# A change to a kernel

A Trainium2 kernel in raw Bass. Each change is traced through the code before it is run; then its result is given, and at the end why.

## The inputs

From the reference program:

~~~python
kernel_name = 'mk_gnn_ffn_d4_gnn_r8_4c58d2'
~~~

The reference program's inputs, by name, type and shape:

~~~text
x: float32 [6250, 256]
src: int32 [100000]
dst: int32 [100000]
edge_attr_64: float32 [100000, 64]
node_vec1: float32 [6250, 1]
L0_gnn_ln_gamma: float32 [256]
L0_gnn_ln_beta: float32 [256]
L0_gnn_Wq: float32 [256, 256]
L0_gnn_bq: float32 [256]
L0_gnn_Wk: float32 [256, 256]
L0_gnn_bk: float32 [256]
L0_gnn_Wv: float32 [256, 256]
L0_gnn_bv: float32 [256]
L0_gnn_Wskip: float32 [256, 256]
L0_gnn_bskip: float32 [256]
L0_ffn_gamma: float32 [256]
L0_ffn_beta: float32 [256]
L0_ffn_Wr: float32 [256, 8]
L0_ffn_br: float32 [8]
L0_ffn_W1: float32 [8, 256, 512]
L0_ffn_b1: float32 [8, 512]
L0_ffn_W2: float32 [8, 512, 256]
L0_ffn_b2: float32 [8, 256]
L1_gnn_w0: float32 [256, 256]
L1_gnn_w1: float32 [256, 256]
L1_ffn_W_gat: float32 [256, 16]
L1_ffn_att_src: float32 [4, 4]
L1_ffn_att_dst: float32 [4, 4]
L1_ffn_b_gat: float32 [16]
L1_ffn_ln_gamma: float32 [16]
L1_ffn_ln_beta: float32 [16]
L1_ffn_W1: float32 [4, 256, 512]
L1_ffn_b1: float32 [4, 512]
L1_ffn_W2: float32 [4, 512, 256]
L1_ffn_b2: float32 [4, 256]
L1_ffn_edge_index: int32 [2, 131072]
L2_gnn_W_self: float32 [256, 256]
L2_gnn_W_func: float32 [256, 256]
L2_gnn_W_att: float32 [1, 576]
L2_ffn_router_w: float32 [8, 256]
L2_ffn_w1: float32 [8, 256, 256]
L2_ffn_b1: float32 [8, 256]
L2_ffn_w2: float32 [8, 256, 256]
L2_ffn_b2: float32 [8, 256]
L3_gnn_weight: float32 [256, 256]
L3_gnn_attn_l: float32 [4, 64]
L3_gnn_attn_r: float32 [4, 64]
L3_ffn_gate_w: float32 [256, 8]
L3_ffn_gate_b: float32 [8]
L3_ffn_w1: float32 [8, 256, 1024]
L3_ffn_b1: float32 [8, 1024]
L3_ffn_w2: float32 [8, 1024, 256]
L3_ffn_b2: float32 [8, 256]
~~~

## The kernel

This version passes the check below. Parts that the changes do not touch are left out, as marked.

~~~python
from contextlib import ExitStack
import concourse.bass as bass
from concourse import mybir
F32 = mybir.dt.float32
BF16 = mybir.dt.bfloat16
I32 = mybir.dt.int32
U32 = mybir.dt.uint32
ALU = mybir.AluOpType
ACT = mybir.ActivationFunctionType
AX = mybir.AxisListType
ds = bass.ds
P = 128
N = 6250
D = 256
DC = D // P
T = -(-N // P)
LAST = N - (T - 1) * P
Q = 4
# ... lines 19 to 25 left out
    def sb(self, name, shape, dt=F32):
        return self.ctx.enter_context(self.nc.sbuf_tensor(f"{self.name}_{name}", shape, dt))
    def ps(self, name, shape, dt=F32):
        return self.ctx.enter_context(self.nc.psum_tensor(f"{self.name}_{name}", shape, dt))
# ... lines 30 to 49 left out
def steps(eng, n, stages, lead=4, tail=0, unroll=2, in_order=False):
    total = n + max(lag for lag, _ in stages)
    if not in_order:
        stages = sorted(stages, key=lambda s: -s[0])
    def emit(s, slot, peeled):
        turns = [fn(s - lag, (slot - lag) % unroll) for lag, fn in stages if not peeled or 0 <= s - lag < n]
        turns = [t for t in turns if t is not None]
        while turns:
            turns = [t for t in turns if next(t, turns) is not turns]
    rounds = max(0, (n - lead - tail) // unroll)
    for s in range(min(lead, total)):
        emit(s, s % unroll, True)
    if rounds:
        with eng.Fori(0, rounds) as i:
            for k in range(unroll):
                emit(i * unroll + (lead + k), (lead + k) % unroll, False)
    for s in range(lead + unroll * rounds, total):
        emit(s, s % unroll, True)
def fixed(q):
    return isinstance(q, int)
def wait_free(eng, sem, count, q, need=1):
    if not fixed(q) or count >= need:
        eng.wait_ge(sem, count)
# ... lines 73 to 107 left out
        sb = lambda n, s, dt: ctx.enter_context(nc.sbuf_tensor(f"{name}_{n}", s, dt))
        self.src = sb("src", [P, self.tiles], I32)
# ... lines 110 to 112 left out
def sort_edges(nc, core, L, src_d, dst_d, attr_d=None, watt_d=None):
    C, CC, TE = L.cols, L.chunk, L.tiles
    assert C % CC == 0 and L.edges % 2 == 0
    full, rest = L.edges // C, L.edges % C
    with Phase(nc, f"sort_{L.name}") as ph:
        src = ph.sb("src", [P, C], I32)
# ... lines 119 to 121 left out
        far = ph.sb("far", [P, C])
# ... lines 123 to 125 left out
        rows = ph.sb("rows", [P, C], I32)
# ... lines 127 to 147 left out
        listed, filled, d, placed, tot, colsum, colend, blksum, slots, nothing, staged, stored, attr_in, ewd = [
            ph.sem(n) for n in ("listed", "filled", "dve", "placed", "tot", "colsum", "colend", "blksum", "slots",
                                "nothing", "staged", "stored", "attr_in", "attr_done")]
# ... lines 151 to 163 left out
        with nc.Block() as block:
            @block.sync
            def _(sp):
# ... lines 167 to 185 left out
                sp.dma_start(fill[:].rearrange("p t k -> p (t k)"),
                             L.dram.rearrange("(p t) k -> p (t k)", p=P)).then_inc(slots, 16)
            @block.vector
            def _(dve):
                n = [0]
                def done(ins):
                    n[0] += 1
                    ins.then_inc(d, 1)
# ... lines 194 to 285 left out
                dve.tensor_copy(rows[:], rl[:]).then_inc(tot, 1)
                dve.wait_ge(slots, 17)
                dve.tensor_copy(L.src[:], fill[:, :, 0])
                dve.tensor_copy(L.dst[:], fillf[:, :, 1])
                if L.extra is not None:
                    dve.tensor_copy(L.extra[:], fillf[:, :, 2])
            @block.tensor
            def _(pe):
# ... lines 294 to 300 left out
                for k in range(nblk):
                    ins = pe.matmul(blk[:, k, 0:bw], core.ones[0:T, 0:1], cmp[:, k * bw:(k + 1) * bw],
                                    start=True, stop=True)
                ins.then_inc(blksum, 1)
            @block.scalar
            def _(act):
                act.wait_ge(tot, 4)
                def stage(q, par):
                    wait_free(act, freed[par], (q - par) * (8 * Q), q)
                    w = min(Q, C - Q * q) if fixed(q) else Q
                    act.copy(stage_rec[:, par, 0:4 * w], rec[:, ds(q * Q, w), :].rearrange("p c k -> p (c k)"))
                    act.copy(stage_row[:, par, 0:w], rows[:, ds(q * Q, w)]).then_inc(staged, 1)
                steps(act, cols_q, [(0, stage)], tail=1)
            @block.gpsimd
            def _(pool):
                pool.iota(slot_i[:], pattern=[[1, TE]], base=0, channel_multiplier=0).then_inc(slots, 1)
                pool.wait_ge(placed, 16)
                bound = pool.to_reg(P * TE - 1)
                def store(q, par):
# ... lines 320 to 322 left out
                    for j in range(w):
                        pool.indirect_dma_start(
                            L.dram, bass.IndirectOffsetOnAxis(ap=stage_row[:, par, j:j + 1], axis=0),
                            stage_rec[:, par, 4 * j:4 * j + 4], None,
                            bounds_check=bound, oob_is_err=False).then_inc(freed[par], 16)
                steps(pool, cols_q, [(0, store)], tail=1)
class Own:
# ... lines 330 to 334 left out
    def mark(self, ins):
        self.k += 1
        ins.then_inc(self.sem, 1)
# ... lines 338 to 340 left out
    def then(self, ins):
        self.mark(ins)
        self.eng.wait_ge(self.sem, self.first + self.k)
def copy_f(dve, out, in_):
    return dve.tensor_scalar(out, in_, 1.0, None, ALU.mult)
def rows_of(table, t, a=0, b=None):
    return table[ds(t * P, P), a:(table.shape[1] if b is None else b)]
def statistics(nc, core, inp, name):
    with Phase(nc, name) as ph:
        st = ph.sb("st", [P, T, 6])
# ... lines 351 to 355 left out
        with nc.Block() as block:
            @block.vector
            def _(dve):
                with dve.Fori(0, T) as t:
                    dve.bn_stats(st[:, ds(t, 1), :].rearrange("p o d -> p (o d)"),
# ... lines 361 to 363 left out
                o.then(dve.tensor_tensor(half[:], st[:, :, 1], st[:, :, 4], ALU.subtract))
                o.then(dve.tensor_scalar(half[:], half[:], 0.5, None, ALU.mult))
                o.then(dve.tensor_tensor(half[:], half[:], half[:], ALU.mult))
                o.then(dve.tensor_tensor(mean[:], st[:, :, 1], st[:, :, 4], ALU.add))
                o.then(dve.tensor_scalar(mean[:], mean[:], 0.5, None, ALU.mult))
                o.then(dve.tensor_tensor(ve[:], st[:, :, 2], st[:, :, 5], ALU.add))
# ... lines 370 to 384 left out
def normalize(nc, core, out, name, add=True):
    with Phase(nc, name) as ph:
        z_ready = ph.sem("z_ready")
        with nc.Block() as block:
            @block.scalar
            def _(act):
                def scale(t, par):
                    act.activation(out[:, ds(t, 1), :].rearrange("p o d -> p (o d)"),
                                   core.x[:, ds(t, 1), :].rearrange("p o d -> p (o d)"), ACT.Identity,
                                   bias=core.nmean[:, ds(t, 1)], scale=core.rstd[:, ds(t, 1)]).then_inc(z_ready, 1)
                steps(act, T, [(0, scale)])
            if add:
                @block.vector
                def _(dve):
# ... lines 399 to 402 left out
                    steps(dve, T, [(0, add_z)])
def load_transposed(nc, core, parts, name):
    with Phase(nc, name) as ph:
        raw = ph.sb("raw", [P, 2 * len(parts), D])
        tp = ph.ps("tp", [P, 2, 512])
        got, turned, copied = [ph.sem(n) for n in ("got", "turned", "copied")]
# ... lines 409 to 412 left out
        with nc.Block() as block:
            @block.sync
            def _(sp):
                for k, dst, w, r0, n in pieces:
                    sp.dma_start(raw[0:n, k, :], w[r0:r0 + n, :]).then_inc(got, 16)
            @block.tensor
            def _(pe):
                pe.wait_ge(got, 16 * len(pieces))
# ... lines 421 to 429 left out
            def _(act):
                i = 0
                for k, dst, w, r0, n in pieces:
                    for c in range(DC):
                        act.wait_ge(turned, i + 1)
                        act.copy(dst[:, c, r0:r0 + n], tp[:, i % 2, 0:n]).then_inc(copied, 1)
                        i += 1
def project(nc, core, name, inp, nout, w_loads, w_sb=None, bias_loads=(), affine=None, add_to_x=False,
            stores=(), keep_z=None, to_sbuf=(), att=(), att_loads=()):
    with Phase(nc, name) as ph:
        W = w_sb if w_sb is not None else ph.sb("w", [P, DC, nout])
# ... lines 441 to 445 left out
        ztp = ph.ps("ztp", [P, 2, 512])
        op = ph.ps("op", [P, 2, banks, 512])
        bias = ph.sb("bias", [P, nout]) if bias_loads else None
        gb = ph.sb("gb", [P, 2, D]) if affine else None
        attw = ph.sb("attw", [P, len(att), D]) if att else None
        prod = ph.sb("prod", [P, 2, D]) if att else None
        (loaded, z_raw, aff, z_ready, turned, zt_ready, out_done, evac, own_att, sbuf_done, xadd) = [
            ph.sem(n) for n in ("loaded", "z_raw", "affine", "z_ready", "turned", "zt_ready", "out_done", "evac",
                                "own_att", "sbuf_done", "xadd")]
        st = [ph.sem("stored0"), ph.sem("stored1")]
# ... lines 456 to 458 left out
        with nc.Block() as block:
            @block.sync
            def _(sp):
                def ld(dst, src):
                    sp.dma_start(dst, src).then_inc(loaded, 16)
# ... lines 464 to 466 left out
                for c0, v in bias_loads:
                    ld(bias[:, c0:c0 + v.shape[0]], v.rearrange("(o n) -> o n", o=1).to_broadcast([P, v.shape[0]]))
# ... lines 469 to 473 left out
                def store(t, par):
# ... lines 475 to 477 left out
                    for table, what, a, b, c0 in stores:
                        if isinstance(what, str):
                            src = zs[:, par, a:b] if what == "z" else osb[:, par, a:b]
                        else:
                            src = what[:, ds(t, 1), a:b].rearrange("p o d -> p (o d)")
                        sp.dma_start(rows_of(table, t, c0, c0 + b - a), src).then_inc(st[par], 16)
                if stores:
                    steps(sp, T, [(0, store)])
                    sp.wait_ge(st[0], per_store * ((T + 1) // 2))
                    sp.wait_ge(st[1], per_store * (T // 2))
            @block.scalar
            def _(act):
                def scale(t, par):
# ... lines 491 to 493 left out
                    if any(isinstance(s[1], str) and s[1] == "z" for s in stores):
                        wait_free(act, st[par], (t - par) * (per_store // 2), t)
                    act.activation(zs[:, par, :], inp[:, ds(t, 1), :].rearrange("p o d -> p (o d)"), ACT.Identity,
                                   bias=core.nmean[:, ds(t, 1)], scale=core.rstd[:, ds(t, 1)]).then_inc(z_raw, 1)
                def copy_t(t, par):
                    act.wait_ge(turned, t + 1)
                    wait_free(act, out_done, t - 1, t)
                    act.copy(zt[:, par].rearrange("p c k -> p (c k)"), ztp[:, par, 0:DC * P]).then_inc(zt_ready, 1)
                def to_sb(t, par):
                    act.wait_ge(evac, t + 1)
                    for k, (dst, c0) in enumerate(to_sbuf):
                        ins = act.copy(dst[:, ds(t, 1), :].rearrange("p o d -> p (o d)"),
                                       osb[:, par, c0:c0 + dst.shape[2]])
                    ins.then_inc(sbuf_done, 1)
                stages = [(0, scale), (1, copy_t)]
                if to_sbuf:
                    stages.append((2, to_sb))
                steps(act, T, stages)
            @block.tensor
            def _(pe):
                pe.wait_ge(loaded, 16 * n_loads[0])
                def turn(t, par):
                    pe.wait_ge(zsem, (t + 1) * zper)
                    wait_free(pe, zt_ready, t - 1, t)
                    for c in range(DC):
                        ins = pe.transpose(ztp[:, par, c * P:(c + 1) * P], zs[:, par, c * P:(c + 1) * P],
                                           core.ident[:])
                    ins.then_inc(turned, 1)
                def multiply(t, par):
                    pe.wait_ge(zt_ready, t + 1)
                    wait_free(pe, evac, t - 1, t)
                    for b in range(banks):
                        for c in range(DC):
                            ins = pe.matmul(op[:, par, b, 0:bw], zt[:, par, c, :], W[:, c, b * bw:(b + 1) * bw],
                                            start=(c == 0), stop=(c == DC - 1))
                    ins.then_inc(out_done, 1)
                steps(pe, T, [(0, turn), (1, multiply)])
            @block.vector
            def _(dve):
# ... lines 533 to 536 left out
                def finish_z(t, par):
# ... lines 538 to 542 left out
                    ins = None
                    zq = zs[:, par, :].unsqueeze(1)
                    if add_to_x:
                        ins = dve.tensor_tensor(core.x[:, ds(t, 1), :], core.x[:, ds(t, 1), :], zq, ALU.add)
                    if keep_z is not None:
                        ins = copy_f(dve, keep_z[:, ds(t, 1), :], zq)
                    if ins is not None:
                        ins.then_inc(xadd, 1)
                def evacuate(t, par):
                    dve.wait_ge(out_done, t + 1)
                    if stores:
                        wait_free(dve, st[par], (t - par) * (per_store // 2), t)
                    if to_sbuf:
                        wait_free(dve, sbuf_done, t - 1, t)
                    src = op[:, par, :, 0:bw]
                    dst = osb[:, par, :].rearrange("p (b w) -> p b w", b=banks)
                    if bias is not None:
                        dve.tensor_tensor(dst, src, bias[:].rearrange("p (b w) -> p b w", b=banks),
                                          ALU.add).then_inc(evac, 1)
                    else:
                        dve.tensor_copy(dst, src).then_inc(evac, 1)
                    if att:
                        oa.at(t)
                        dve.wait_ge(evac, t + 1)
                        for k, (dst, c0, heads, width) in enumerate(att):
                            wait_free(dve, own_att, oa.first + (2 * k - 2), t, 1)
                            a = prod[:, k % 2, 0:heads * width]
                            oa.then(dve.tensor_tensor(a, osb[:, par, c0:c0 + heads * width],
                                                      attw[:, k, 0:heads * width], ALU.mult))
                            oa.mark(dve.tensor_reduce(dst[:, ds(t, 1), :].rearrange("p o d -> p (o d)"),
# ... lines 573 to 578 stand in the diff
                                bounds_check=bound, oob_is_err=False).then_inc(sem, 16)
def blocks_of(nc, engine, L, q):
    _, vals = nc.values_load_multi_w_load_instructions(L.block[0:1, ds(q * Q, Q)], engines=(engine,),
                                                       min_val=0, max_val=T - 1,
                                                       skip_runtime_bounds_check_because="made below T on chip")
    return vals
def edge_max(nc, core, L, name, heads, table, width, val, best, queries=None, extra=None, kept=None):
    H, W, dot = heads, width, queries is not None
    with Phase(nc, name) as ph:
        ix = ph.sb("ix", [P, G4, Q], I32)
        rows = ph.sb("rows", [P, G4, Q, W])
        parts = ph.sb("parts", [P, 2, P], BF16)
        rem = ph.sb("rem", [P, 2, Q * H])
        far = ph.sb("far", [P, G4, Q, P], BF16)
# ... lines 593 to 595 left out
        ptp = ph.ps("ptp", [P, P], BF16)
        mx = ph.ps("mx", [P, 4, 512])
        (made, ix_ready, taken, val_own, val_ready, parts_own, far_ready, pt_turned, pt_ready, mx_done, top_own,
         upd_own, s_ready, st_turned, st_ready, q_done, prod_own) = [ph.sem(n) for n in (
             "made", "ix_ready", "taken", "val_own", "val_ready", "parts_own", "far_ready", "pt_turned", "pt_ready",
# ... lines 601 to 612 stand in the diff
            @block.gpsimd
            def _(pool):
                pool.memset(minus_far[:], -FAR).then_inc(made, 1)
                pool.memset(sel[:], 0.0).then_inc(made, 1)
                for k in range(3):
                    pool.wait_ge(made, k + 2)
                    pool.affine_select(out=sel[:], in_=sel[:], compare_op=ALU.not_equal, fill=1.0,
                                       base=-k * Q * H, pattern=[[-1, Q * H], [0, P]],
                                       channel_multiplier=1).then_inc(made, 1)
                bound = pool.to_reg(N - 1)
                def gather(q, slot):
# ... lines 624 to 640 stand in the diff
                    act.copy(pt[:, slot % 2, :], ptp[:]).then_inc(pt_ready, 1)
# ... lines 642 to 659 stand in the diff
                    pe.wait_ge(st_ready, q + 1)
                    wait_free(pe, prod_own, q, q)
                    for j in range(Q):
                        ins = pe.matmul(qe[:, j, :], st[:, slot % 2, j, :],
                                        queries[:, ds(b[j], 1), :].rearrange("p o d -> p (o d)"),
                                        start=True, stop=True)
                    ins.then_inc(q_done, 1)
                def turn_parts(q, slot):
                    pe.wait_ge(parts_own, (q + 1) * 5)
                    wait_free(pe, pt_ready, q, q)
                    pe.transpose(ptp[:], parts[:, slot % 2, :],
                                 core.ident_b[:]).then_inc(pt_turned, 1)
                def spread(q, slot):
                    pe.wait_ge(pt_ready, q + 1)
                    pe.wait_ge(far_ready, q + 1)
                    for j in range(Q):
                        if H == 1:
                            out = mx[:, slot % 2, j * P:(j + 1) * P]
                            if j == 0:
                                wait_free(pe, top_own, q - 1, q)
# ... lines 680 to 721 stand in the diff
                    op.at(q)
                    v = val[:, ds(q * Q, Q), :]
                    sh = lambda ap: ap.rearrange("p (q h) -> p q h", h=H)
                    hi, mid, lo = (sh(parts[:, slot % 2, k * Q * H:(k + 1) * Q * H]) for k in range(3))
                    r = sh(rem[:, slot % 2, :])
                    wait_free(dve, pt_turned, q - 1, q)
                    op.mark(copy_f(dve, hi, v))
# ... lines 729 to 740 left out
                def update(q, slot):
                    b = blocks_of(nc, mybir.EngineType.DVE, L, q)
# ... lines 743 to 749 left out
                    for j in range(Q + (H > 1)):
# ... lines 751 to 755 left out
                        k = j - (H > 1)
                        if k >= 0:
                            dve.wait_ge(top_own, q + 1 if H == 1 else q * Q + (k + 1))
                            wait_free(dve, upd_own, q * Q + k, q)
# ... lines 760 to 767 stand in the diff
    HA = H * (2 if slope is not None else 1)
    R = W + H
# ... lines 770 to 776 stand in the diff
        got = [ph.gathered_sem(k) for k in range(G4)]
        if H:
            st = ph.sb("st", [P, 2, Q, P])
            wr = ph.sb("weighted", [P, 2, Q, R])
            e = ph.sb("e", [P, 2, Q, HA])
            stp = ph.ps("stp", [P, 2, Q, P])
            mep = ph.ps("mep", [P, 2, 512])
            st_turned, st_ready, me_done, e_own, ex_ready = [ph.sem(n) for n in (
                "st_turned", "st_ready", "me_done", "e_own", "ex_ready")]
            e_per = 5 if slope is not None else 1
        n = L.quads
        with nc.Block() as block:
            if kept is None:
                @block.gpsimd
                def _(pool):
                    bound = pool.to_reg(N - 1)
                    def gather(q, slot):
                        if H:
                            wait_free(pool, rows_used, q - (G4 - 1), q)
                        else:
# ... lines 797 to 809 stand in the diff
                    act.copy(st[:, slot % 2], stp[:, slot % 2]).then_inc(st_ready, 1)
                def expo(q, slot):
                    act.wait_ge(e_own, (q + 1) * e_per)
                    wait_free(act, out_done, (q - 1) * Q, q)
                    act.activation(wr[:, slot % 2, :, W:R], e[:, slot % 2, :, 0:H], ACT.Exp,
                                   scale=scale).then_inc(ex_ready, 1)
                stages = [(0, index)] * (kept is None)
# ... lines 817 to 823 stand in the diff
                    pe.wait_ge(s_ready, q + 1)
                    wait_free(pe, st_ready, q - 1, q)
                    for j in range(Q):
                        ins = pe.transpose(stp[:, slot % 2, j, :], s4[:, slot, j, :], core.ident[:])
                    ins.then_inc(st_turned, 1)
                def maxima(q, slot):
                    b = blocks_of(nc, mybir.EngineType.PE, L, q)
                    pe.wait_ge(st_ready, q + 1)
                    wait_free(pe, e_own, (q - 1) * e_per, q)
                    for j in range(Q):
                        ins = pe.matmul(mep[:, slot % 2, j * HA:(j + 1) * HA], st[:, slot % 2, j, :],
                                        ma[:, ds(b[j], 1), :].rearrange("p o d -> p (o d)"), start=True, stop=True)
                    ins.then_inc(me_done, 1)
                def collect(q, slot):
                    if H:
# ... lines 839 to 860 stand in the diff
                    yield
                    dve.wait_ge(me_done, q + 1)
                    wait_free(dve, ex_ready, q - 1, q)
                    oe.at(q)
# ... lines 865 to 879 left out
                                                         op0=ALU.mult, op1=ALU.max))
                        yield
                        oe.wait()
                        oe.mark(dve.tensor_tensor(mx, sc, mx, ALU.subtract))
# ... lines 884 to 891 stand in the diff
                    c = W // H
                    by_head = lambda ap: ap.rearrange("p q (h c) -> p q h c", h=H)
                    dve.tensor_tensor(by_head(r[:, :, 0:W]), by_head(src), bc(r[:, :, W:R], 3, [P, Q, H, c]),
                                      ALU.mult).then_inc(rows_used, 1)
                def add(q, slot):
                    b = blocks_of(nc, mybir.EngineType.DVE, L, q)
                    for j in range(Q):
                        dve.wait_ge(out_done, q * Q + (j + 1))
                        wait_free(dve, acc_own, q * Q + j, q)
                        a = acc[:, ds(b[j], 1), :]
# ... lines 902 to 910 stand in the diff
        tb = ph.sb("tb", [P, 2, table.shape[1]]) if table is not None else None
        v = ph.sb("v", [P, 2, D])
        den = ph.sb("den", [P, T, 2 * heads]) if heads else None
        has = ph.sb("has", [P, T, 2]) if select else None
        got = [ph.sem("got0"), ph.sem("got1")]
        own, pre = ph.sem("own"), ph.sem("pre")
        per = 1 + 2 * (heads > 0) + 2 * select
        with nc.Block() as block:
            if table is not None:
                @block.sync
                def _(sp):
                    def load(t, par):
                        wait_free(sp, own, (t - 1) * per, t)
                        sp.dma_start(tb[:, par, :], rows_of(table, t)).then_inc(got[par], 16)
                    steps(sp, T, [(0, load)])
            @block.vector
            def _(dve):
# ... lines 928 to 936 left out
                def tile(t, par):
# ... lines 938 to 940 left out
                    if heads:
# ... lines 942 to 946 left out
                        dve.wait_ge(got[par], (t - par) * 8 + 16)
# ... lines 948 to 956 left out
                steps(dve, T, [(0, tile)])
class Core:
    def __init__(self, nc, ctx):
        sb = lambda n, s, dt=F32: ctx.enter_context(nc.sbuf_tensor(n, s, dt))
# ... lines 961 to 966 left out
        self.ident_b = sb("ident_b", [P, P], BF16)
        self.ident4_b = sb("ident4_b", [P, 4, P], BF16)
# ... lines 969 to 971 left out
def load_x(nc, core, x):
    with Phase(nc, "load_x") as ph:
        zeroed, got = ph.sem("zeroed"), ph.sem("got")
        with nc.Block() as block:
# ... lines 976 to 979 left out
            def _(sp):
                sp.dma_start(core.x[:, 0:T - 1, :], x[0:(T - 1) * P, :].rearrange("(t p) d -> p t d", p=P)).then_inc(got, 16)
                sp.wait_ge(zeroed, 1)
                sp.dma_start(core.x[0:LAST, T - 1, :], x[(T - 1) * P:N, :]).then_inc(got, 16)
                sp.wait_ge(got, 32)
# ... lines 985 to 1000 left out
def layer0_gnn(nc, core, main, w):
# ... lines 1002 to 1004 left out
    with ExitStack() as ctx:
        sb = lambda n, s, dt=F32: ctx.enter_context(nc.sbuf_tensor(n, s, dt))
        best = sb("l0_best", [P, T, 4])
        score = sb("l0_score", [P, main.tiles, 4])
        acc = sb("l0_acc", [P, T, D + 4])
        queries = acc[:, :, 0:D]
        with nc.sbuf_tensor("l0_z", [P, T, D], F32) as z:
# ... lines 1012 to 1022 left out
        edge_max(nc, core, main, "l0_max", 4, keys, D, score, best, queries=queries)
        fill(nc, "l0_fill_acc", [(acc[:], 0.0)])
        edge_sum(nc, core, main, "l0_sum", acc, D, table=values, heads=4, val=score, ma=best, scale=0.125)
        finish_gnn(nc, core, "l0_finish", acc, 4, table=skip)
# ... lines 1027 to 1032 left out
        sb = lambda n, s, dt=F32: ctx.enter_context(nc.sbuf_tensor(f"{name}_{n}", s, dt))
# ... lines 1034 to 1037 left out
def route(nc, core, R, logits, mode, capacity=None):
    E, K, runs = R.E, R.K, R.runs
    with Phase(nc, f"{R.name}_route") as ph:
# ... lines 1041 to 1043 left out
        both = ph.sb("both", [P, T, E])
# ... lines 1045 to 1062 left out
        pre = ph.ps("pre", [P, T * E])
        totp = ph.ps("totp", [P, T * E])
# ... lines 1065 to 1168 left out
def dispatch(nc, core, R, z, sorted_rows):
    K, total = R.K, R.runs * S2
    with Phase(nc, f"{R.name}_put") as ph:
        zero = ph.sb("zero", [P, 2 * D])
        rows = ph.sb("rows", [P, G4, D])
        ix = ph.sb("ix", [P, G4, K], I32)
        zeroed, cleared, staged, taken = [ph.sem(n) for n in ("zeroed", "cleared", "staged", "taken")]
        put = [ph.gathered_sem(k) for k in range(G4)]
        with nc.Block() as block:
# ... lines 1178 to 1188 left out
            def _(act):
                def stage(t, slot):
                    wait_free(act, put[slot], (t - slot) * (16 * K // G4), t)
                    act.copy(ix[:, slot, :], R.put[:, ds(t, 1), :].rearrange("p o k -> p (o k)"))
                    act.copy(rows[:, slot, :], z[:, ds(t, 1), :].rearrange("p o d -> p (o d)")).then_inc(staged, 1)
                steps(act, T, [(0, stage)], unroll=G4)
            @block.gpsimd
            def _(pool):
                pool.wait_ge(cleared, 16)
                bound = pool.to_reg(total - 1)
# ... lines 1199 to 1207 left out
def experts(nc, core, R, sorted_rows, results, w1, b1, w2, b2, act_fn):
    E, _, HID = w1.shape
    HC = HID // P
    runs = R.runs
    with Phase(nc, f"{R.name}_ffn") as ph:
# ... lines 1213 to 1229 left out
        with nc.Block() as block:
# ... lines 1231 to 1259 left out
            def _(pe):
# ... lines 1261 to 1263 left out
                def turn(q, par):
                    pe.wait_ge(x_in[par], (q - par) * 8 + 16)
                    wait_free(pe, xt_ready, q - 1, q)
                    for h in range(2):
                        for c in range(DC):
                            ins = pe.transpose(xtp[:, par, c, h * P:(h + 1) * P], xs[:, par, h, c * P:(c + 1) * P],
                                               core.ident[:])
                    ins.then_inc(turned, 1)
                def up(q, par):
                    pe.wait_ge(xt_ready, q + 1)
                    pe.wait_ge(w1_in[par], (q - par) * 8 + 16)
                    for k in range(HC):
# ... lines 1276 to 1279 left out
                        for c in range(DC):
                            ins = pe.matmul(hp[:, k % 4, 0:S2], w1b[:, par, c, k * P:(k + 1) * P], xt[:, par, c, :],
                                            start=(c == 0), stop=(c == DC - 1))
                        ins.then_inc(h_done, 1)
                def down(q, par):
# ... lines 1285 to 1287 left out
                    for h in range(2):
                        for k in range(HC):
                            ins = pe.matmul(yp[:, par, h, :], ht[:, par, k, h * P:(h + 1) * P], w2b[:, par, k, :],
                                            start=(k == 0), stop=(k == HC - 1))
                    ins.then_inc(y_done, 1)
                steps(pe, runs, [(0, turn), (1, up), (2, down)])
            @block.scalar
            def _(act):
                act.wait_ge(b_turned, 1)
                act.copy(b1t[:], hp[:, 0, 0:E * HC]).then_inc(b_ready, 1)
                act.wait_ge(b_ready, 1)
                def activate(q, par):
# ... lines 1300 to 1302 left out
                    for k in range(HC):
                        act.wait_ge(h_done, q * HC + (k + 1))
                        act.activation(ht[:, par, k, :], hp[:, k % 4, 0:S2], act_fn,
                                       bias=b1t[:, ds(e * HC + k, 1)]).then_inc(ht_ready, 1)
# ... lines 1307 to 1319 left out
def combine(nc, core, R, results, products=None):
# ... lines 1321 to 1323 left out
    with Phase(nc, f"{R.name}_take") as ph:
        rows = ph.sb("rows", [P, G4, K, D])
        ix = ph.sb("ix", [P, G4, K], I32)
# ... lines 1327 to 1330 left out
        got = [ph.gathered_sem(k) for k in range(G4)]
        with nc.Block() as block:
            @block.scalar
            def _(act):
                def stage(t, slot):
                    wait_free(act, got[slot], (t - slot) * (16 * K // G4), t)
                    act.copy(ix[:, slot, :], R.take[:, ds(t, 1), :].rearrange("p o k -> p (o k)")).then_inc(staged, 1)
                steps(act, T, [(0, stage)], unroll=G4)
            @block.gpsimd
            def _(pool):
                bound = pool.to_reg(total - 1)
                def gather(t, slot):
# ... lines 1343 to 1345 left out
                    for k in range(K):
                        pool.indirect_dma_start(rows[:, slot, k, :], None, results,
                                                bass.IndirectOffsetOnAxis(ap=ix[:, slot, k:k + 1], axis=0),
                                                bounds_check=bound, oob_is_err=False).then_inc(got[slot], 16)
                steps(pool, T, [(0, gather)], unroll=G4)
            @block.vector
            def _(dve):
                o = Own(dve, own, K)
                def add(t, slot):
                    dve.wait_ge(got[slot], (t - slot) * (16 * K // G4) + 16 * K)
# ... lines 1356 to 1384 left out
def mixture(nc, core, name, logits, mode, k, z, w1, b1, w2, b2, act_fn, capacity=None):
    with ExitStack() as ctx:
        R = Routing(nc, ctx, name, w1.shape[0], k)
# ... lines 1388 to 1392 left out
        combine(nc, core, R, results, products=z if capacity is not None else None)
def layer0_ffn(nc, core, w):
    with ExitStack() as ctx:
        sb = lambda n, s, dt=F32: ctx.enter_context(nc.sbuf_tensor(n, s, dt))
# ... lines 1397 to 1404 left out
def layer1_gnn(nc, core, back, w):
    feats = nc.dram_tensor("l1_feats", [T * P, D], F32).ap()
    with nc.sbuf_tensor("l1_acc", [P, T, D], F32) as acc:
# ... lines 1408 to 1412 left out
def layer2_ffn(nc, core, w):
    with ExitStack() as ctx:
        sb = lambda n, s, dt=F32: ctx.enter_context(nc.sbuf_tensor(n, s, dt))
        z = sb("m2_z", [P, T, D])
        logits = sb("m2_logits", [P, T, 8])
        wr = sb("m2_router", [P, DC, 8])
# ... lines 1419 to 1426 left out
        sb = lambda n, s, dt=F32: ctx.enter_context(nc.sbuf_tensor(n, s, dt))
# ... lines 1428 to 1433 left out
def gat_self(nc, core, acc, ma, own_rows):
    H, C = 4, 4
# ... lines 1436 to 1457 left out
def gat_scores(nc, core, acc, scores, w):
    H, C = 4, 4
# ... lines 1460 to 1511 left out
def layer1_ffn(nc, core, gat, w):
    HE = 16
    table = nc.dram_tensor("gat_table", [T * P, 4 + HE], F32).ap()
    with ExitStack() as ctx:
        sb = lambda n, s, dt=F32: ctx.enter_context(nc.sbuf_tensor(n, s, dt))
# ... lines 1517 to 1522 left out
        with nc.sbuf_tensor("gat_kept", [P, gat.tiles, 4 + HE], F32) as kept:
# ... lines 1524 to 1534 left out
        with nc.sbuf_tensor("gat_z", [P, T, D], F32) as z:
# ... lines 1536 to 1549 left out
        sb = lambda n, s, dt=F32: ctx.enter_context(nc.sbuf_tensor(n, s, dt))
# ... lines 1551 to 1553 left out
        score = sb("l2_score", [P, main.tiles, 1])
# ... lines 1555 to 1567 left out
def layer3_gnn(nc, core, src_d, dst_d, w):
    H, C = 4, D // 4
    table = nc.dram_tensor("l3_table", [T * P, D + 4], F32).ap()
    left = nc.dram_tensor("l3_left", [T * P, 4], F32).ap()
    with ExitStack() as ctx:
        sb = lambda n, s, dt=F32: ctx.enter_context(nc.sbuf_tensor(n, s, dt))
# ... lines 1574 to 1581 left out
        with Phase(nc, "l3_mix") as ph:
            idx = ph.sb("idx", [P, T, 2], I32)
            ix = ph.sb("ix", [P, G4, 2], I32)
            rows = ph.sb("rows", [P, G4, D + 4])
# ... lines 1586 to 1589 left out
            prod = ph.sb("prod", [P, D])
            mixed = ph.sb("mixed", [P, 2, C])
            zeroed, listed, staged, taken, kept, own, ready, done, mix = [ph.sem(n) for n in (
                "zeroed", "listed", "staged", "taken", "kept", "own", "ready", "done", "mix")]
            got = [ph.gathered_sem(k) for k in range(G4)]
            with nc.Block() as block:
# ... lines 1596 to 1605 left out
                def _(act):
                    act.wait_ge(listed, 64)
                    def stage(t, slot):
                        wait_free(act, got[slot], (t - slot) * 8, t)
# ... lines 1610 to 1616 left out
                def _(pool):
                    bound = pool.to_reg(N - 1)
                    def gather(t, slot):
                        wait_free(pool, kept, t - 3, t)
                        pool.wait_ge(staged, t + 1)
                        pool.sem_inc(taken, 1)
                        pool.indirect_dma_start(rows[:, slot, :], None, table,
                                                bass.IndirectOffsetOnAxis(ap=ix[:, slot, 0:1], axis=0),
                                                bounds_check=bound, oob_is_err=False).then_inc(got[slot], 16)
                        pool.indirect_dma_start(lrow[:, slot, :], None, left,
                                                bass.IndirectOffsetOnAxis(ap=ix[:, slot, 1:2], axis=0),
                                                bounds_check=bound, oob_is_err=False).then_inc(got[slot], 16)
                    steps(pool, T, [(0, gather)], unroll=G4)
                @block.vector
                def _(dve):
                    dve.memset(idx[:], 0).then_inc(zeroed, 1)
                    def keep(t, slot):
                        dve.wait_ge(got[slot], (t - slot) * 8 + 32)
                        copy_f(dve, xt[:, ds(t, 1), :], rows[:, slot, 0:D].unsqueeze(1))
                        dve.tensor_tensor(alpha[:, ds(t, 1), :], lrow[:, slot, :].unsqueeze(1),
                                          rows[:, slot, D:D + H].unsqueeze(1), ALU.add).then_inc(kept, 1)
# ... lines 1638 to 1668 left out
        core = Core(nc, ctx)
# ... lines 1670 to 1706 left out
~~~

## The check

Each version is built for the chip and then run in the instruction-level simulator with its race detector on. The run must end, and the outputs must be finite and agree with the reference within bounds. A version can fail by a data race, a semaphore race, a deadlock, NaN or inf, wrong values, a read of memory that it has not written, or a refusal by the build. The simulator fills memory that was never written with NaN and refuses most reads of bytes that still belong to an earlier tile. The race detector takes semaphore waits and drains, with what follows from them, as order. Queue order serves between TensorE's matmuls and transposes, except in the row-tile case below; on another engine it does not order a compute instruction's write after an earlier compute instruction's read, whatever the distance. It also counts as data races, when nothing orders them, two engines on one PSUM bank and 32-partition quadrant, reads included; two matmuls from different row tiles of one tiling mode into one bank and quadrant; and two Pool instructions in which different Q7 cores both read or both write the same 16 partitions, the cores being counted from each operand's start partition. A wait on an engine's compute instruction covers its earlier compute instructions. Most reads of SBUF or PSUM bytes last written under another tensor's name are refused, padding included.

## Change 1, to the kernel above

~~~diff
--- before.py
+++ after.py
@@ -573,6 +573,7 @@
                                                       a.rearrange("p (h w) -> p h w", h=heads), AX.X, ALU.add))
                 steps(dve, T, [(0, finish_z), (1, evacuate)])
 G4 = 4
+S8 = 8
 def gather_quad(pool, table, ix, rows, sem, bound):
     for j in range(Q):
         pool.indirect_dma_start(rows[:, j, :], None, table, bass.IndirectOffsetOnAxis(ap=ix[:, j:j + 1], axis=0),
@@ -601,12 +602,12 @@
              "mx_done", "top_own", "upd_own", "s_ready", "st_turned", "st_ready", "q_done", "prod_own")]
         zeroed = ph.sem("zeroed")
         got = [ph.gathered_sem(k) for k in range(G4)]
-        s4 = ph.sb("s4", [P, G4, Q, P], BF16)
+        s4 = ph.sb("s4", [P, S8, Q, P], BF16)
         minus_far = ph.sb("minus_far", [P, 1])
         if dot:
             st = ph.sb("st", [P, 2, Q, P])
             prod = ph.sb("prod", [P, Q, W])
-            stp = ph.ps("stp", [P, 2, Q, P], BF16)
+            stp = ph.ps("stp", [P, Q, P], BF16)
             qe = ph.ps("qe", [P, Q, W])
         n = L.quads
         with nc.Block() as block:
@@ -624,17 +625,17 @@
                     wait_free(pool, val_ready, q - (G4 - 1), q)
                     pool.wait_ge(ix_ready, q + 1)
                     pool.sem_inc(taken, 1)
-                    gather_quad(pool, table, ix[:, slot], rows[:, slot], got[slot], bound)
-                steps(pool, n, [(0, gather)], unroll=G4, lead=12)
+                    gather_quad(pool, table, ix[:, slot % G4], rows[:, slot % G4], got[slot % G4], bound)
+                steps(pool, n, [(0, gather)], unroll=S8, lead=16)
             @block.scalar
             def _(act):
                 def index(q, slot):
-                    wait_free(act, got[slot], (q - slot) * (16 * Q // G4), q)
-                    act.copy(ix[:, slot, :], L.src[:, ds(q * Q, Q)]).then_inc(ix_ready, 1)
+                    wait_free(act, got[slot % G4], (q - slot % G4) * (16 * Q // G4), q)
+                    act.copy(ix[:, slot % G4, :], L.src[:, ds(q * Q, Q)]).then_inc(ix_ready, 1)
                 def copy_st(q, slot):
                     act.wait_ge(st_turned, q + 1)
                     wait_free(act, q_done, q - 1, q)
-                    act.copy(st[:, slot % 2], stp[:, slot % 2]).then_inc(st_ready, 1)
+                    act.copy(st[:, slot % 2], stp[:]).then_inc(st_ready, 1)
                 def copy_pt(q, slot):
                     act.wait_ge(pt_turned, q + 1)
                     wait_free(act, mx_done, (q - 1) * Q, q)
@@ -642,18 +643,18 @@
                 def exclude(q, slot):
                     act.wait_ge(s_ready, q + 1)
                     wait_free(act, mx_done, (q - 3) * Q, q)
-                    act.activation(far[:, slot], s4[:, slot], ACT.Identity, bias=minus_far[:],
+                    act.activation(far[:, slot % G4], s4[:, slot], ACT.Identity, bias=minus_far[:],
                                    scale=FAR).then_inc(far_ready, 1)
                 act.wait_ge(made, 1)
-                steps(act, n, [(0, index)] + [(1, copy_st)] * dot + [(3, exclude), (5, copy_pt)], unroll=G4, lead=12)
+                steps(act, n, [(0, index)] + [(1, copy_st)] * dot + [(3, exclude), (5, copy_pt)], unroll=S8, lead=16)
             @block.tensor
             def _(pe):
                 pe.wait_ge(made, 5)
                 def turn_s(q, slot):
                     pe.wait_ge(s_ready, q + 1)
-                    wait_free(pe, st_ready, q - 1, q)
+                    wait_free(pe, st_ready, q, q)
                     for j in range(Q):
-                        ins = pe.transpose(stp[:, slot % 2, j, :], s4[:, slot, j, :], core.ident_b[:])
+                        ins = pe.transpose(stp[:, j, :], s4[:, slot, j, :], core.ident_b[:])
                     ins.then_inc(st_turned, 1)
                 def query(q, slot):
                     b = blocks_of(nc, mybir.EngineType.PE, L, q)
@@ -680,42 +681,43 @@
                         else:
                             out = mx[:, j, 0:H * P]
                             wait_free(pe, top_own, q * Q + (j - Q + 1), q)
-                        pe.matmul(out, far[:, slot, j, :], core.ident4_b[:, 0:H, :].rearrange("p h k -> p (h k)"),
+                        pe.matmul(out, far[:, slot % G4, j, :], core.ident4_b[:, 0:H, :].rearrange("p h k -> p (h k)"),
                                   start=True, stop=False, skip_group_check=True)
                         for h in range(H):
                             ins = pe.matmul(out[:, h * P:(h + 1) * P], sel[:, j * H + h, :], pt[:, slot % 2, :],
                                             start=False, stop=(h == H - 1), skip_group_check=True)
                         ins.then_inc(mx_done, 1)
-                steps(pe, n, [(1, turn_s), (2, query)] * dot + [(5, turn_parts), (6, spread)], unroll=G4, lead=12)
+                steps(pe, n, [(1, turn_s), (2, query)] * dot + [(5, turn_parts), (6, spread)], unroll=S8, lead=16,
+                      in_order=True)
             @block.vector
             def _(dve):
                 op = Own(dve, parts_own, 5)
                 dve.memset(parts[:], 0.0).then_inc(zeroed, 1)
                 dve.wait_ge(zeroed, 1)
                 def onehot(q, slot):
-                    wait_free(dve, far_ready, q - 3, q)
+                    wait_free(dve, far_ready, q - 7, q)
                     if dot:
-                        wait_free(dve, st_turned, q - 3, q)
+                        wait_free(dve, st_turned, q - 7, q)
                     dve.tensor_tensor(s4[:, slot], bc(core.row[:], 1, [P, Q, P]),
                                       bc(L.dst[:, ds(q * Q, Q)], 2, [P, Q, P]), ALU.is_equal).then_inc(s_ready, 1)
                 def score(q, slot):
-                    dve.wait_ge(got[slot], (q - slot) * (16 * Q // G4) + 16 * Q)
+                    dve.wait_ge(got[slot % G4], (q - slot % G4) * (16 * Q // G4) + 16 * Q)
                     out = val[:, ds(q * Q, Q), :]
                     if dot:
                         dve.wait_ge(q_done, q + 1)
-                        dve.tensor_tensor(prod[:], rows[:, slot], qe[:], ALU.mult).then_inc(prod_own, 1)
+                        dve.tensor_tensor(prod[:], rows[:, slot % G4], qe[:], ALU.mult).then_inc(prod_own, 1)
                         yield
                         dve.wait_ge(prod_own, q + 1)
                         dve.tensor_reduce(out, prod[:].rearrange("p q (h c) -> p q h c", h=H), AX.X,
                                           ALU.add).then_inc(val_ready, 1)
                     else:
                         if kept is not None:
-                            copy_f(dve, kept[:, ds(q * Q, Q), :], rows[:, slot]).then_inc(val_ready, 1)
+                            copy_f(dve, kept[:, ds(q * Q, Q), :], rows[:, slot % G4]).then_inc(val_ready, 1)
                         elif extra is not None:
-                            dve.tensor_tensor(out, rows[:, slot, :, 0:H],
+                            dve.tensor_tensor(out, rows[:, slot % G4, :, 0:H],
                                               extra[:, ds(q * Q, Q)].unsqueeze(2), ALU.add).then_inc(val_ready, 1)
                         else:
-                            copy_f(dve, out, rows[:, slot, :, 0:H]).then_inc(val_ready, 1)
+                            copy_f(dve, out, rows[:, slot % G4, :, 0:H]).then_inc(val_ready, 1)
                     yield
                 def split(q, slot):
                     dve.wait_ge(val_ready, q + 1)
@@ -760,8 +762,8 @@
                             m = best[:, ds(b[k], 1), :]
                             dve.tensor_tensor(m, m, top[:, k, :].unsqueeze(1), ALU.max).then_inc(upd_own, 1)
                             yield
-                steps(dve, n, [(1, onehot), (3, score), (4, split), (7, update)], lead=12,
-                      unroll=G4)
+                steps(dve, n, [(0, onehot), (3, score), (4, split), (7, update)], lead=16,
+                      unroll=S8)
 def edge_sum(nc, core, L, name, acc, width, table=None, kept=None, heads=0, val=None, ma=None, slope=None,
              scale=1.0):
     H, W = heads, width
@@ -770,7 +772,7 @@
     with Phase(nc, name) as ph:
         ix = ph.sb("ix", [P, G4, Q], I32)
         rows = ph.sb("rows", [P, G4, Q, W]) if kept is None else None
-        s4 = ph.sb("s4", [P, G4, Q, P])
+        s4 = ph.sb("s4", [P, S8, Q, P])
         o = ph.ps("o", [P, Q, 512])
         (ix_ready, taken, s_ready, out_done, acc_own, rows_used) = [ph.sem(n) for n in (
             "ix_ready", "taken", "s_ready", "out_done", "acc_own", "rows_used")]
@@ -797,13 +799,13 @@
                             wait_free(pool, out_done, (q - (G4 - 1)) * Q, q)
                         pool.wait_ge(ix_ready, q + 1)
                         pool.sem_inc(taken, 1)
-                        gather_quad(pool, table, ix[:, slot], rows[:, slot], got[slot], bound)
-                    steps(pool, n, [(0, gather)], unroll=G4, lead=8)
+                        gather_quad(pool, table, ix[:, slot % G4], rows[:, slot % G4], got[slot % G4], bound)
+                    steps(pool, n, [(0, gather)], unroll=S8, lead=8)
             @block.scalar
             def _(act):
                 def index(q, slot):
-                    wait_free(act, got[slot], (q - slot) * (16 * Q // G4), q)
-                    act.copy(ix[:, slot, :], L.src[:, ds(q * Q, Q)]).then_inc(ix_ready, 1)
+                    wait_free(act, got[slot % G4], (q - slot % G4) * (16 * Q // G4), q)
+                    act.copy(ix[:, slot % G4, :], L.src[:, ds(q * Q, Q)]).then_inc(ix_ready, 1)
                 def copy_st(q, slot):
                     act.wait_ge(st_turned, q + 1)
                     wait_free(act, me_done, q - 1, q)
@@ -817,7 +819,7 @@
                 if H:
                     stages += [(1, copy_st), (3, expo)]
                 if stages:
-                    steps(act, n, stages, unroll=G4, lead=8)
+                    steps(act, n, stages, unroll=S8, lead=8)
             @block.tensor
             def _(pe):
                 def turn_s(q, slot):
@@ -839,22 +841,22 @@
                         pe.wait_ge(rows_used, q + 1)
                     else:
                         pe.wait_ge(s_ready, q + 1)
-                        pe.wait_ge(got[slot], (q - slot) * (16 * Q // G4) + 16 * Q)
+                        pe.wait_ge(got[slot % G4], (q - slot % G4) * (16 * Q // G4) + 16 * Q)
                     for j in range(Q):
                         wait_free(pe, acc_own, q * Q + (j - Q + 1), q)
-                        rhs = wr[:, slot % 2, j, :] if H else rows[:, slot, j, :]
+                        rhs = wr[:, slot % 2, j, :] if H else rows[:, slot % G4, j, :]
                         ins = pe.matmul(o[:, j, 0:R], s4[:, slot, j, :], rhs, start=True, stop=True)
                         ins.then_inc(out_done, 1)
                 if H:
-                    steps(pe, n, [(2, maxima), (1, turn_s), (4, collect)], unroll=G4, lead=8, in_order=True)
+                    steps(pe, n, [(2, maxima), (1, turn_s), (4, collect)], unroll=S8, lead=8, in_order=True)
                 else:
-                    steps(pe, n, [(2, collect)], unroll=G4, lead=8)
+                    steps(pe, n, [(2, collect)], unroll=S8, lead=8)
             @block.vector
             def _(dve):
                 if H:
                     oe = Own(dve, e_own, e_per)
                 def onehot(q, slot):
-                    wait_free(dve, out_done, (q - 3) * Q, q)
+                    wait_free(dve, out_done, (q - 7) * Q, q)
                     dve.tensor_tensor(s4[:, slot], bc(core.row[:], 1, [P, Q, P]),
                                       bc(L.dst[:, ds(q * Q, Q)], 2, [P, Q, P]), ALU.is_equal).then_inc(s_ready, 1)
                 def exponent(q, slot):
@@ -884,8 +886,8 @@
                 def weigh(q, slot):
                     dve.wait_ge(ex_ready, q + 1)
                     if kept is None:
-                        dve.wait_ge(got[slot], (q - slot) * (16 * Q // G4) + 16 * Q)
-                        src = rows[:, slot]
+                        dve.wait_ge(got[slot % G4], (q - slot % G4) * (16 * Q // G4) + 16 * Q)
+                        src = rows[:, slot % G4]
                     else:
                         src = kept[:, ds(q * Q, Q), kept.shape[2] - W:]
                     r = wr[:, slot % 2]
@@ -902,9 +904,9 @@
                         dve.tensor_tensor(a, a, o[:, j, 0:R].unsqueeze(1), ALU.add).then_inc(acc_own, 1)
                         yield
                 if H:
-                    steps(dve, n, [(1, onehot), (2, exponent), (3, weigh), (5, add)], unroll=G4, lead=8)
+                    steps(dve, n, [(0, onehot), (2, exponent), (3, weigh), (5, add)], unroll=S8, lead=8)
                 else:
-                    steps(dve, n, [(1, onehot), (3, add)], unroll=G4, lead=8)
+                    steps(dve, n, [(0, onehot), (3, add)], unroll=S8, lead=8)
 def finish_gnn(nc, core, name, acc, heads, table=None, select=False):
     W = D
     with Phase(nc, name) as ph:
~~~

### Trace

1. Hunks in order.
 - `S8 = 8` is added.
 - edge_max: `s4` grows from G4 to S8 slots, and `stp` shrinks from `[P, 2, Q, P]` to `[P, Q, P]` BF16.
 - Pool and ACT: `slot` becomes `slot % G4` for `ix`, `rows`, `got` and `far`; unroll 8, lead 16.
 - PE: `turn_s` waits `st_ready >= q`, not q-1; `spread` reads `far[:, slot % G4]`; stages run `in_order`.
 - DVE: `onehot` moves from lag 1 to lag 0 with waits at q-7; `score` uses `slot % G4`.
 - edge_sum: `s4` gets S8 slots, with the same modulus edits; unroll 8, lead 8, `onehot` at lag 0 with `(q - 7) * Q`.

2. Does `slot` still equal q mod 8? In `steps` the loop body emits `i * unroll + (lead + k)` with slot `(lead + k) % unroll`, and each stage gets `(slot - lag) % unroll`. Leads 16 and 8 are multiples of 8. At s=19, lag 3: q=16, slot=(3-3)%8=0. At s=18, lag 3: q=15, slot=(2-3)%8=7. The tail starts at lead+8*rounds, also a multiple of 8. So slot%4 = q%4 and slot%2 = q%2 everywhere. The largest looped s is at most n-1, and the smallest looped q is 16-7=9 in edge_max and 8-5=3 in edge_sum, so no looped count is negative.

3. Are the `got` counts right? Each gather adds 4*16=64 to `got[q % 4]`. The wait is `(q - slot % G4) * 16 + 64`: q=0 gives 64, q=5 gives 4*16+64=128, q=13 gives 12*16+64=256, which is four gathers (1, 5, 9, 13). `index(13)` waits 192, the three earlier ones, before it rewrites `ix[:, 1]`. Gather 13 is issued only after `ix_ready >= 14`, so no later gather can fill the count early. For `rows`, gather(q) waits `val_ready >= q-3`, which covers score(q-4). Each count closes exactly.

4. `s4` with 8 slots in edge_max: onehot(8) overwrites slot 0, read by exclude(0) and turn_s(0). It waits `far_ready >= 1` and, with dot, `st_turned >= 1`. For q=20 both counts are 13, covering 0..12, and 12 is the slot's former user. For q<8 the count is below 1 and the slot is fresh. In edge_sum `(q - 7) * Q` at q=8 is 4, collect(0) complete; turn_s(0) precedes collect(0) on PE and a wait covers earlier instructions. No reader remains.

5. `far` keeps four slots. exclude(q) waits `mx_done >= (q-3)*Q`, so spread(q-4) has finished. `spread` reads `far[:, slot % G4]` after `far_ready >= q+1`. Writer and reader use the same modulus.

6. Single-slot `stp`: could PE write while ACT reads the bank? turn_s(q) now waits `st_ready >= q`, so copy_st(q-1) has finished reading; copy_st(q) waits `st_turned >= q+1`. turn_s(0) has an empty buffer. The transposes write j*128 BF16 columns, 1024 bytes, unit step and even runs, within one bank. `st[:, slot % 2]` is rewritten after `q_done >= q-1`, hence query(q-2). The `st_ready >= q` wait is also what makes placing turn_s ahead of query acceptable.

7. Banks in edge_max: `ptp` 256 bytes, `mx` 8192, `stp` now 1024 (2048 before), `qe` 4096. Might `qe` start in the second half of the `stp` bank? `mx[:, j, 0:H * P]` with H=4 is a whole 2 KiB matmul output, one bank at most by the Trainium skill's PSUM page, and `mx` is declared after the 256-byte `ptp`; so tensors must start on bank boundaries in the passing version. Then the tally is 1+4+1+2 = 8 banks, unchanged.

8. Deadlock in edge_max with dot, PE order turn_s(s-1), query(s-2), turn_parts(s-5), spread(s-6).
 - turn_s(s-1) needs onehot(s-1) and copy_st(s-2), ACT step s-1.
 - ACT step s-1 runs copy_pt(s-6), exclude(s-4), copy_st(s-2). copy_pt(s-6) needs turn_parts(s-6), PE step s-1; exclude(s-4) needs spread(s-8), PE step s-2; copy_st(s-2) needs turn_s(s-2), PE step s-1, and query(s-4). All lie before PE step s.
 - query(s-2) needs `prod_own >= s-2`, the product of score(s-3), DVE step s.
 - DVE step s: `onehot` has no yield, so it is emitted when the list is built, first. It needs exclude(s-8) and turn_s(s-8). Then update(s-7) needs spread(s-7), PE step s-1; split(s-4) needs `pt_turned >= s-5`, turn_parts(s-6), PE step s-1; score(s-3) needs query(s-3), PE step s-1.
 - spread(s-6) with H>1 needs `top_own` from update(s-7), DVE step s, which needs PE step s-1 only.
 Every edge goes back a step or to an earlier place in a step, so there is no cycle. First trips: s=1 runs turn_s(0) without a free wait; s=2 turn_s(1) needs copy_st(0), which needs turn_s(0).

9. Without dot, PE runs turn_parts(s-5) before spread(s-6), reversed from before. `ptp` has one slot: turn_parts(q) waits `pt_ready >= q`, copy_pt(q-1), whose own wait is spread(q-3). At step s that is spread(s-8), done at PE step s-2. split(s-5) is in DVE step s-1. `pt` is rewritten only after spread(q-2). The swap holds.

10. edge_sum with heads: `weigh` and `onehot` have no yield, so DVE step s emits weigh(s-3), onehot(s), then add(s-5) and exponent(s-2). weigh(s-3) needs expo(s-3), ACT step s, which needs exponent(s-3), DVE step s-1, and collect(s-5), PE step s-1. That collect needs add(s-6) and weigh(s-5), both earlier. onehot(s) needs collect(s-8), PE step s-4. Without heads, add(s-3) needs collect(s-3), PE step s-1. Nothing waits forward.

11. Did the old `far_ready` or `st_turned` waits on DVE order something else? `prod` is rewritten after split(s-4) has waited `val_ready >= s-3`, emitted ahead of score(s-3)'s product; `parts` has `pt_turned`; `rows` is read after `got`. Each has its own wait in the printed lines. `top` handling is partly left out, but it is not touched.

12. Space: edge_max adds 4096 bytes, edge_sum 8192. In layer 0, edge_sum's buffers come to about 64+16384+16384+4096+8320, near 45 KiB, less than the 50176 bytes of `l0_z`, which is outside its scope by then. edge_max is smaller. For the gat phase with `gat_kept`, the tile count is left out, so no total can be formed. Register use by `blocks_of` under eight-fold unrolling likewise depends on unseen code; the peeled code already makes many such calls.

13. Weighing: no race, cycle or wrong count was found. The riskiest new access is the transpose into single-slot `stp` ahead of query, closed by `wait_free(pe, st_ready, q, q)`; next is the reuse of `s4`, closed by the q-7 waits. What remains is unseen space in the gat layers. The forecast is a pass.

Verdict before the run: it passes the check (chance of passing: 82 in 100).

### Result

The version passed the check.

## Why change 1 passed

A near version failed with a data race:

~~~text
PsumBankConflict: PSUM bank conflict (core 0): Activation READ(l0_max_stp) and the earlier PE WRITE(l0_max_stp) both use PSUM bank 5, partitions 0-31, and nothing orders them: the earlier instruction is PE instruction #308 and engine Activation is only synchronized with PE instructions through #304.
Prior Instruction I-1916 :  PE Matmult out=[dt.bfloat16@l0_max_stp_set+896:[[1024, 128], [1, 128]]] in=[dt.bfloat16@ident_b_set:[[128, 128], [1, 128]], dt.bfloat16@l0_max_s4_set+896:[[4096, 128], [1, 128]]] start_tensor_calc=True stop_tensor_calc=True is_transpose=True tile_size=(128, 128) tile_position=(0, 0)  update:S[l0_max_st_turned]++1
[cut]
~~~

From that version to this one:

~~~diff
--- before.py
+++ after.py
@@ -608,5 +608,5 @@
             st = ph.sb("st", [P, 2, Q, P])
             prod = ph.sb("prod", [P, Q, W])
-            stp = ph.ps("stp", [P, 2, Q, P], BF16)
+            stp = ph.ps("stp", [P, Q, P], BF16)
             qe = ph.ps("qe", [P, Q, W])
         n = L.quads
@@ -636,5 +636,5 @@
                     act.wait_ge(st_turned, q + 1)
                     wait_free(act, q_done, q - 1, q)
-                    act.copy(st[:, slot % 2], stp[:, slot % 2]).then_inc(st_ready, 1)
+                    act.copy(st[:, slot % 2], stp[:]).then_inc(st_ready, 1)
                 def copy_pt(q, slot):
                     act.wait_ge(pt_turned, q + 1)
@@ -653,7 +653,7 @@
                 def turn_s(q, slot):
                     pe.wait_ge(s_ready, q + 1)
-                    wait_free(pe, st_ready, q - 1, q)
+                    wait_free(pe, st_ready, q, q)
                     for j in range(Q):
-                        ins = pe.transpose(stp[:, slot % 2, j, :], s4[:, slot, j, :], core.ident_b[:])
+                        ins = pe.transpose(stp[:, j, :], s4[:, slot, j, :], core.ident_b[:])
                     ins.then_inc(st_turned, 1)
                 def query(q, slot):
~~~

The riskiest place is the new PE order. Before the change, PE stages ran with the larger lag first, so `query` for quad q-1 preceded `turn_s` for quad q. Its `pe.wait_ge(st_ready, q + 1)` meant that ACT had copied `stp` for quad q-1, so `st_ready, q - 1` in `turn_s` sufficed. With `in_order=True`, `turn_s` comes first and that cover is gone.

The near version kept two `stp` slots and the q-1 wait. Two slots take 2*4*128*2 = 2048 bytes, exactly one bank, so alternate slots do not separate the engines. Its message names a PE write at `stp` offset 896 = 512+384: slot 1, j=3. ACT is synchronized through #304, four instructions before #308. The pair is likely `turn_s` for quad 1 against `copy_st` reading quad 0.

Here `wait_free(pe, st_ready, q, q)` makes PE wait for the copy of quad q-1, and `copy_st` waits `st_turned, q + 1`. The two alternate on the bank. The rule, from the checker's statement, the message and the skill's PSUM page, is that two engines on one bank and quadrant need an order even at different addresses.

On a chip. No chip run of this version is shown, and a pass in the simulator leaves that open.

The trace in hindsight. The forecast was right. Step 6 decided it: `turn_s` for q waits for the copy of q-1, and the step says this wait makes "placing turn_s ahead of query acceptable". It did not say that the old two slots shared one bank, though step 7 gives 2048 bytes. Step 7 inferred bank starts from the `mx` matmul width; bank 5 in the message agrees with `ptp` in one bank and `mx` in four. Step 12 left the gat space and the register use of `blocks_of` open because lines are left out; the pass settles both for the build.

To carry over. When a change reorders stages on the TensorE queue, check which waits in the stage that used to come first protected the later one, and count PSUM buffers by bank and quadrant, since two slots in one bank do not separate a TensorE write from a ScalarE read.
